# A change to a kernel

A Trainium2 kernel in raw Bass. Each change is traced through the code before it is run; then its result is given, and at the end why.

## The inputs

From the reference program:

~~~python
kernel_name = 'mk_adaln_ffn_d2_seqx_r8_12a081'
~~~

The reference program's inputs, by name, type and shape:

~~~text
x: float32 [8, 128, 512]
itok_B_2_6: int32 [8]
itok_B_0_23: int32 [8]
L0_cond_W_gate: float32 [1376, 512]
L0_cond_W_up: float32 [1376, 512]
L0_cond_W_down: float32 [512, 1376]
L0_cond_A_gate: float32 [1, 16, 16, 512]
L0_cond_B_gate: float32 [1, 16, 1376, 16]
L0_cond_A_up: float32 [1, 16, 16, 512]
L0_cond_B_up: float32 [1, 16, 1376, 16]
L0_cond_A_down: float32 [1, 16, 16, 1376]
L0_cond_B_down: float32 [1, 16, 512, 16]
L0_ffn_gate_w: float32 [1792, 512]
L0_ffn_gate_su: float32 [1792, 4]
L0_ffn_gate_sv: float32 [4, 512]
L0_ffn_up_w: float32 [1792, 512]
L0_ffn_up_su: float32 [1792, 4]
L0_ffn_up_sv: float32 [4, 512]
L0_ffn_down_w: float32 [512, 1792]
L0_ffn_down_su: float32 [512, 4]
L0_ffn_down_sv: float32 [4, 1792]
L1_cond_W: float32 [512, 512]
L1_cond_b: float32 [512]
L1_cond_lora_As: float32 [32, 512, 16]
L1_cond_lora_Bs: float32 [32, 16, 512]
L1_ffn_gate_q: int32 [1792, 512]
L1_ffn_gate_s: float32 [1792, 4]
L1_ffn_up_q: int32 [1792, 512]
L1_ffn_up_s: float32 [1792, 4]
L1_ffn_down_q: int32 [512, 1792]
L1_ffn_down_s: float32 [512, 14]
~~~

## The kernel

This version passes the check below. Parts that the changes do not touch are left out, as marked.

~~~python
from collections import namedtuple
from contextlib import ExitStack
import concourse.bass as bass
from concourse import mybir
F32 = mybir.dt.float32
F32R = mybir.dt.float32r
I32 = mybir.dt.int32
ALU = mybir.AluOpType
ACT = mybir.ActivationFunctionType
P = 128
H = 512
HK = H // P
TOK = 1024
CT = 512
CH = TOK // CT
NB = 8
BC = NB // CH
R = 16
RB = BC * R
# ... lines 20 to 25 left out
ACT_TILES = 7
# ... lines 27 to 33 left out
CUT = 6
# ... lines 35 to 37 left out
NBP = NKD + H // BP
# ... lines 39 to 44 left out
def plan_phases():
# ... lines 46 to 56 left out
    t0, g0, d0, m0, raw0 = 0, 0, 0, 0, [-16, 0]
    phases = []
    for name, kind, layer, part, tiles, first, loads, prep in steps:
# ... lines 60 to 71 left out
def plan_groups():
    gate_up = [("g", 0, "a"), ("g", 1, "v"), ("u", 0, "a"), ("g", 2, "v"), ("u", 1, "v"), ("u", 2, "a"), ("u", 3, "v"), ("g", 3, "v")]
    groups = []
    def add(n, name, k, by):
# ... lines 76 to 88 left out
def adaln_ffn(nc, d, out):
    phases = plan_phases()
    following = dict(zip(phases, phases[1:]))
# ... lines 92 to 94 left out
    with ExitStack() as ctx:
# ... lines 96 to 101 left out
        def sem(name):
            return ctx.enter_context(nc.semaphore(name))
        KB = 1024
# ... lines 105 to 111 left out
        xp = place("xp", [P, HK, TOK], F32, at["xp"])
# ... lines 113 to 131 left out
        x_hi, x_lo = ({n: place(f"x{n}_{part}", [P, HK // 2, CT], F32R, x_at[n] + 4 * KB * at_half) for n in x_at}
                      for at_half, part in enumerate(("hi", "lo")))
        x_total = {n: place(f"x{n}_total", [P, HK // 2, CT], F32, x_at[n] + 4 * KB) for n in (6, 4, 3, 1, 7)}
# ... lines 135 to 139 left out
        m2_copy, diff, part_sum, up0, gate0, gate1 = ([place(f"{name}_{s}", [P, CT], F32, spare[s][n]) for s in range(2)]
# ... lines 141 to 173 left out
        ps_gates, ps_ups, ps_downs = (ctx.enter_context(nc.psum_tensor(f"ps_{n}", [P, TOK], F32)) for n in ("gate", "up", "down"))
        ps_m = ctx.enter_context(nc.psum_tensor("ps_m", [P, WT], F32))
        ps_gate, ps_up, ps_down = ([ps[:, c * CT:(c + 1) * CT] for c in range(CH)] for ps in (ps_gates, ps_ups, ps_downs))
        group_banks = [ps_gates, ps_m, ps_downs, ps_ups]
        seven_banks = [(ps_up[0], ps_gate[1], ps_gate[0]), (ps_down[1], ps_down[0], ps_up[1])]
# ... lines 179 to 198 left out
        pack_hi_done, pack_step, pack_ready = sem("pack_hi_done"), sem("pack_step"), sem("pack_ready")
        m_ready = sem("m_ready")
        w_prod = sem("w_prod")
        w_hi_done, w_ready = sem("w_hi_done"), sem("w_ready")
        gate_ready, up_ready = sem("gate_ready"), sem("up_ready")
# ... lines 204 to 210 stand in the diff
        gate1_done, up0_done = sem("gate1_done"), sem("up0_done")
        base_done = sem("base_done")
        int_in = [sem(f"int_in{s}") for s in range(2)]
        int_done = sem("int_done")
# ... lines 215 to 221 left out
        sum_done = sem("sum_done")
        h_hi_done, h_ready = sem("h_hi_done"), sem("h_ready")
        t_sums, t_lo_rows, t_masked = sem("t_sums"), sem("t_lo_rows"), sem("t_masked")
        t_added, t_hi_done = sem("t_added"), sem("t_hi_done")
        t_hi_rows, t_lo_rows_done = sem("t_hi_rows"), sem("t_lo_rows_done")
        out_done = sem("out_done")
        def chunk(c):
            return slice(c * CT, (c + 1) * CT)
# ... lines 230 to 232 left out
            if ph.layer == "cond" and ph.part == 1 and isinstance(i, int) and 2 * i + jj == ph.tiles - 1:
# ... lines 234 to 254 left out
        def next_piece(ph, j):
            p = {"cond gate/up a": j + 2, "cond down a": CUT + j - 1, "cond gate/up b": CUT + j + 3}[ph.name]
            first, last = (3, CUT) if ph.name == "cond gate/up a" else (CUT, NBP)
# ... lines 258 to 286 left out
        def has_adapters(ph):
            return ph.name in ("cond down b", "cond1")
# ... lines 289 to 295 left out
        def tile_steps(eng, ph, step, in_loop=True, peeled=0):
# ... lines 297 to 305 left out
            for j in range(2 * looped, ph.tiles):
                if j + 1 < ph.tiles:
                    step(j // 2, j % 2, ph, j // 2, j % 2 + 1)
                else:
                    step(j // 2, j % 2, following.get(ph), 0, 0)
        def w_prod_count(ph, i, jj):
            return ph.m0 + 2 * i + jj + 1
        def h_seen(ph):
            return {"cond1": CH * HK}.get(ph.name, 0)
# ... lines 315 to 317 left out
        def is_seven(ph):
            return ph is not None and ph.layer == "ffn0" and ph.kind == "gate_up"
# ... lines 320 to 322 left out
            return (2, 6, 4, 3, 1, 5, 7) if q == 0 else (2, 3, 1, 4, 5, 6, 7)
        def seven_count(q, n):
            return 7 * q + seven_order(q).index(n) + 1
        def bank_before(q):
# ... lines 327 to 335 stand in the diff
            first = phases[0]
            if j == 1:
                slot_free(CH * 2)
                prepare(first, 1, 1)
            elif j > 2:
                slot_free(CH * j)
                prepare(*((first, (j + 1) // 2, (j + 1) % 2) if j + 1 < first.tiles else (following[first], 0, 0)))
# ... lines 343 to 353 left out
        def _(sp):
            def load_tile(ph, i, jj):
                s = slot(ph, jj, i)
                if not isinstance(i, int) or ph.t0 + 2 * i + jj > 2:
                    sp.wait_ge(w_ready, ph.t0 + 2 * i + jj - 2)
                elif ph.t0 + 2 * i + jj == 2:
                    sp.wait_ge(start_lo, started("w", 1))
                n = columns(ph)
                if ph.kind == "gate_up":
# ... lines 363 to 368 left out
                    sp.dma_start(w_raw[:, s, :], src[ds(f, 1)].rearrange("a p n -> (a p) n")).then_inc(raw_in[s], 16)
                    return
                o = 2 * i + jj
                if ph.layer == "cond":
                    src = d[("cond_dn_a", "cond_dn_b")[ph.part]]
                    main = src.shape[2]
                    sp.dma_start(w_raw[:, s, 0:main], src[o]).then_inc(raw_in[s], 16)
                    if ph.part:
                        sp.dma_start(w_raw[0:F0_TAIL, s, main:n], d["cond_dn_tail"][o]).then_inc(raw_in[s], 16)
                elif ph.layer == "cond1":
                    sp.dma_start(w_raw[:, s, 0:n], d["cond1_w"][o]).then_inc(raw_in[s], 16)
                else:
                    sp.dma_start(w_raw[:, s, 0:n], d["ffn0_dn"][ph.part, o]).then_inc(raw_in[s], 16)
            for n, item in enumerate(start):
                if n == 2:
                    sp.dma_start(ids0[:, :], d["ids0"]).then_inc(ids_in[0], 16)
                if item[0] == "w":
                    half = slice(item[1] * HK * P, (item[1] + 1) * HK * P)
                    sp.dma_start(w_raw[:, 0, half], d["cond_gu"][0][:, half]).then_inc(w_first_in[item[1]], 16)
                else:
                    _, c, k = item
                    sp.dma_start(xp[:, k, chunk(c)], d["x"][k][:, chunk(c)]).then_inc(x_in[c][k], 16)
            sp.wait_ge(ids_in[0], 16)
            for b in range(BC, NB):
                load_a_gu(sp, b)
            load_tile(phases[0], 0, 1)
            for b in range(BC, NB):
                load_b(sp, b, 0, b_in[b // BC])
            sp.dma_start(ids1[:, :], d["ids1"]).then_inc(ids_in[1], 16)
            for ph in phases:
                if ph.name == "cond1":
                    sp.dma_start(bias[:, :], d["cond1_b"]).then_inc(bias_in, 16)
                    sp.dma_start(s_down[:, :], d["ffn1_down_s"]).then_inc(s_in, 16)
                    sp.dma_start(s_group[:, :, :], d["ffn1_group_s"].rearrange("t p g -> p t g")).then_inc(s_in, 16)
                    for k in range(2):
# ... lines 404 to 410 stand in the diff
                    for j in range(2, 4):
                        load_tile(ph, j // 2, j % 2)
                    unloaded = 2
                pairs = ph.tiles // 2
                if ph.kind == "gate_up":
                    with sp.Fori(unloaded, pairs) as i:
                        load_tile(ph, i, 0)
                        load_tile(ph, i, 1)
                    if ph.tiles % 2:
                        load_tile(ph, pairs, 0)
                else:
                    for o in range(ph.tiles):
                        load_tile(ph, o // 2, o % 2)
            cond1 = named["cond1"]
            for n in range(2 * (ACT_TILES + HK)):
                part, j = divmod(n, ACT_TILES + HK)
                if n < 2:
                    sp.wait_ge(w_ready, cond1.t0 + HK - 2 + n)
                else:
                    sp.wait_ge(int_done, n - 1)
                src = d["ffn1_gu"][ACT_TILES * part + j] if j < ACT_TILES else d["ffn1_dn"][part, j - ACT_TILES]
                sp.dma_start(w_int[:, int_slot(n), 0:stored_columns(n)], src).then_inc(int_in[int_slot(n)], 16)
            for o in range(HK):
                for c in range(CH):
                    if o < HK - 1:
                        sp.wait_ge(out_sum, HK + o + 1)
                    else:
                        sp.wait_ge(last_sum, 2 * c + 2)
                    sp.dma_start(out[o][:, chunk(c)], xp[:, o, chunk(c)]).then_inc(out_done, 16)
            sp.wait_ge(out_done, 16 * CH * HK)
        @block.gpsimd
        def _(pool):
# ... lines 443 to 468 left out
                for v in range(4):
                    row = 32 * q + SR * v
                    pool.dma_start(pack_raw[row:row + SR, :], d["factors"][q]).then_inc(pack_in, 16)
            pool.wait_ge(up_ready, CH * CUT)
# ... lines 473 to 486 stand in the diff
                nc.gpsimd.tensor_tensor(low[:, pieces[1]].rearrange("p (r n) -> p r n", r=2), half[:, :, 0],
                                        half[:, 0:1, 1].to_broadcast([P, 2, 2 * P]), ALU.add).then_inc(w_summed, 1)
                nc.gpsimd.tensor_tensor(low[:, 12 * P:14 * P], raw[:, 4 * P:6 * P], raw[:, 6 * P:8 * P], ALU.add).then_inc(w_summed, 1)
                nc.gpsimd.tensor_tensor(low[:, 8 * P:12 * P], raw[:, 0:4 * P], raw[:, 4 * P:8 * P], ALU.subtract).then_inc(w_summed, 1)
            def seven_act_lo(ph, j, c):
                pool.wait_ge(act_hi_done, products_done(ph, j) + c + 1)
# ... lines 493 to 508 stand in the diff
                for j in range(ACT_TILES):
                    if j > 0:
                        seven_act_lo(ph, j - 1, 0)
                    if j + 1 < ACT_TILES:
# ... lines 513 to 517 left out
            pool.wait_ge(seven_done, 7 * 2 * ACT_TILES)
# ... lines 519 to 523 left out
            def unit_join(u):
                part, j = divmod(u, ACT_TILES)
                pool.wait_ge(dve_read, group_of[part * (ACT_TILES + HK) + j, "u", 3].ev)
                nc.gpsimd.tensor_tensor(up_sum[:, u % 3, :], up_sum[:, u % 3, :], up_more[:, u % 2, :], ALU.add).then_inc(up_done, 1)
            def unit_product(u):
                pool.wait_ge(gate_done, u + 1)
                pool.wait_ge(up_done, u + 1)
                gate = gate_sum[:, u % 4, chunk(1)]
                nc.gpsimd.tensor_tensor(gate, gate, up_sum[:, u % 3, chunk(1)], ALU.mult).then_inc(half_done[1], 1)
            def unit_lo(u):
                pool.wait_ge(unit_hi_done, u + 1)
                j = u % ACT_TILES
                nc.gpsimd.tensor_tensor(act_lo[:, j, :], gate_sum[:, u % 4, :], act_hi[:, j, :].bitcast(F32), ALU.subtract).then_inc(unit_ready, 1)
            def down_sums(part, o):
# ... lines 538 to 540 left out
                nc.gpsimd.tensor_tensor(here, here, down_more[m % 3][:, :], ALU.add).then_inc(more_added, 1)
                pool.wait_ge(more_added, m + 1)
                pool.wait_ge(dve_read, group_of[n, "d", 6].ev)
                nc.gpsimd.tensor_tensor(here, here, down_sum[:, m % 3, :], ALU.add).then_inc(out_sum, 1)
            def last_sums(n, m, o):
                here = xp[:, o, :]
                pool.wait_ge(dve_read, group_of[n, "d", 1].ev)
                nc.gpsimd.tensor_tensor(here, here, down_sum[:, m % 3, :], ALU.add).then_inc(more_added, 1)
                pool.wait_ge(more_added, m + 1)
                pool.wait_ge(dve_read, group_of[n, "d", 3].ev)
                for c in range(CH):
                    nc.gpsimd.tensor_tensor(here[:, chunk(c)], here[:, chunk(c)], down_more[m % 3][:, chunk(c)], ALU.add).then_inc(last_added, 1)
# ... lines 553 to 564 left out
        def _(act):
# ... lines 566 to 569 left out
                    act.wait_ge(m_ready, sum(p.tiles for p in phases if p.prep == "scale"))
# ... lines 571 to 641 left out
            def gate_up_hi(ph, i, jj, c):
                m = widths(ph, i, jj)
                act.wait_ge(prod_done, ph.g0 + CH * (2 * i + jj) + c + 1)
                nc.scalar.activation(act_hi[0:m, ds(2 * i + jj, 1), chunk(c)].rearrange("p a n -> p (a n)"),
                                     gated[0:m, c, :], ACT.Copy).then_inc(act_hi_done, 1)
# ... lines 647 to 650 left out
            def unit_hi(u):
                for c in range(CH):
                    act.wait_ge(half_done[c], u + 1)
                nc.scalar.activation(act_hi[:, u % ACT_TILES, :], gate_sum[:, u % 4, :], ACT.Copy).then_inc(unit_hi_done, 1)
            def scaled(g, out_):
                act.wait_ge(group_ready, g.m + 1)
                nc.scalar.activation(out_, group_bank(g)[:, :], ACT.Copy, scale=group_scale(g)).then_inc(act_read, 1)
# ... lines 658 to 673 left out
            def group_down(n, part, o):
# ... lines 675 to 680 left out
                scaled(group_of[n, "d", 2], down_more[m % 3][:, :])
                if o == 0:
                    unit_silu(last)
                if n + 2 < 2 * (ACT_TILES + HK):
# ... lines 685 to 701 stand in the diff
                    act.wait_ge(w_prod, w_prod_count(ph, 0, j))
                    if j == 0 and q > 0:
                        act.wait_ge(seven_done, 7 * q)
                    value = w_raw[:, s, 2 * P:6 * P]
                else:
                    act.wait_ge(w_summed, 3 * q + (1 if piece == 1 else 3))
                    value = w7_total[j % 2][:, pieces[piece]]
                done = w_hi_done if piece == 2 else piece_hi_done
                nc.scalar.activation(w7_hi[j % 2][:, pieces[piece]], value, ACT.Copy).then_inc(done, 1)
            def seven_act_hi(ph, j, c):
                act.wait_ge(prod_done, products_done(ph, j) + c + 1)
                value = (up0, gate1)[c][j % 2]
                nc.scalar.activation(act_hi[:, j, chunk(c)], value[:, :], ACT.Copy).then_inc(act_hi_done, 1)
            def seven_tile(ph, j, nxt):
# ... lines 716 to 723 stand in the diff
                    piece_hi(ph, j + 1, 0)
                    piece_hi(ph, j + 1, 1)
                act.wait_ge(seven_done, seven_count(q, 4))
                nc.scalar.activation(gate0[j % 2][:, :], bank[:, :], ACT.Silu).then_inc(gate0_silu, 1)
                if nxt is ph:
                    piece_hi(ph, j + 1, 2)
                else:
                    tile_hi(nxt, 0, 0)
                act.wait_ge(gate1_done, q + 1)
                nc.scalar.activation(gate1[j % 2][:, :], gate1[j % 2][:, :], ACT.Silu).then_inc(gate1_silu, 1)
                if nxt is not ph:
                    for c in range(CH):
                        seven_act_hi(ph, j, c)
            def down_tile(ph, o, chunks=range(CH)):
                for c in chunks:
                    if ph.name == "ffn0 down b":
                        act.wait_ge(sum_done, ph.d0 + CH * o + c + 1)
                        nc.scalar.activation(h_hi[:, o, chunk(c)], xp[:, o, chunk(c)], ACT.Copy).then_inc(h_hi_done, 1)
                    elif ph.name == "cond1":
                        act.wait_ge(sum_done, ph.d0 + CH * o + c + 1)
                        nc.scalar.activation(y_hi[:, o, chunk(c)], gated[:, c, :], ACT.Copy).then_inc(h_hi_done, 1)
            def small_t(base, scale):
                for c in range(CH):
                    act.wait_ge(t_sums, base + c + 1)
                    nc.scalar.activation(gated[0:RB, c, :], ps_m[RB:2 * RB, chunk(c)], ACT.Copy, scale=scale).then_inc(t_lo_rows, 1)
                for c in range(CH):
                    hi_of_t(base, c, 1)
            for item in start:
                if item[0] == "w":
                    half = slice(item[1] * HK * P, (item[1] + 1) * HK * P)
                    act.wait_ge(w_first_in[item[1]], 16)
                    nc.scalar.activation(w_hi[:, 0, half], w_raw[:, 0, half], ACT.Copy).then_inc(start_hi, 1)
                else:
                    _, c, k = item
                    act.wait_ge(x_in[c][k], 16)
                    nc.scalar.activation(h_hi[:, k, chunk(c)], xp[:, k, chunk(c)], ACT.Copy).then_inc(start_hi, 1)
            for c in range(CH):
                act.wait_ge(a_gu_in[c], 16 * BC)
                for g in range(2):
                    nc.scalar.activation(a_gu_hi[:, :, c, g], a_gu_raw[:, c * BC:(c + 1) * BC, :].rearrange(
                        "p b (k g r) -> p g k b r", g=2, r=R)[:, g], ACT.Copy).then_inc(a_gu_hi_done, 1)
# ... lines 765 to 772 left out
            for ph in phases:
                def step(i, jj, nxt, ni, njj, ph=ph):
# ... lines 775 to 789 left out
                    if ph.kind == "gate_up":
                        gate_up_tile(ph, i, jj)
                        if ph.layer == "cond":
                            between_tiles(ph, 2 * i + jj)
                    else:
                        down_tile(ph, 2 * i + jj)
                        if ph.name == "cond down a":
                            between_tiles(ph, 2 * i + jj)
                        if ph.name == "ffn0 down b" and jj + 2 * i in (1, 2):
# ... lines 799 to 802 left out
                def adapters_step(ph, o):
# ... lines 804 to 808 left out
                        tile_hi(ph, o // 2 + 1, o % 2)
                    if ph.name == "cond1":
                        down_tile(ph, o)
                        if o == HK - 2:
# ... lines 813 to 823 stand in the diff
                        hi_of_b(p)
                    if ph is phases[0] and j == 3:
                        hi_of_a_dn()
                    if ph is phases[0] and j == 4:
                        hi_of_pack()
                if ph.kind == "gate_up" and ph.d0 > 0:
                    act.wait_ge(down_ready, ph.d0)
                if ph.kind == "down":
                    def step_down(i, jj, nxt, ni, njj, ph=ph, step=step):
                        o = 2 * i + jj
                        if o == 0:
                            if ph.layer == "ffn0":
                                act.wait_ge(seven_done, 7 * ACT_TILES * (ph.part + 1))
                            elif ph.name != "cond1":
                                act.wait_ge(up_ready, ph.g0)
                            else:
                                act.wait_ge(down_ready, ph.d0)
                        elif not has_adapters(ph):
                            act.wait_ge(down_ready, ph.d0 + CH * o)
                        step(i, jj, nxt, ni, njj)
# ... lines 844 to 855 left out
        def _(dve):
# ... lines 857 to 861 left out
            def lo(out_, value, hi):
                return nc.vector.tensor_tensor(out_, value, hi.bitcast(F32), ALU.subtract)
            def tile_product(ph, i, jj):
                s, n = slot(ph, jj, i), columns(ph)
                dve.wait_ge(raw_in[s], raw_count(ph, i, jj))
                dve.wait_ge(m_ready, ph.m0 + 2 * i + jj + 1)
                nc.vector.tensor_tensor(w_raw[:, s, 0:n], w_raw[:, s, 0:n], ps_m[:, 0:n], ALU.mult).then_inc(w_prod, 1)
            def tile_lo(ph, i, jj):
                s, n = slot(ph, jj, i), slice(0, columns(ph))
                dve.wait_ge(w_hi_done, ph.t0 + 2 * i + jj)
                lo(w_lo[:, s, n], w_raw[:, s, n], w_hi[:, s, n]).then_inc(w_ready, 1)
            def lo_of_b(p):
                cols = piece_cols(p)
                dve.wait_ge(b_hi_done, p + 1)
                raw, hi = b_raw[quarter(3), :, cols], b_hi[quarter(3), p % 2, :, 0:cols.stop - cols.start]
                rows, to = piece_rows(p)
                lo(rows[quarter(1), :, to], raw, hi).then_inc(b_step, 1)
# ... lines 879 to 888 left out
            def lo_of_b1(pair):
                dve.wait_ge(b1_hi_done, pair + 1)
                raw, hi = b1_raw[quarter(3), pair, :], b1_hi[quarter(3), pair, :]
# ... lines 892 to 894 left out
            def lo_of_a1():
                for c in range(CH):
                    dve.wait_ge(a1_hi_done, c + 1)
                    hi, low = (a1[:, :, c, x * RB:(x + 1) * RB].rearrange("p k (b r) -> p k b r", r=R) for x in range(2))
                    lo(low, a1_raw[:, c * BC:(c + 1) * BC, :].rearrange("p b (k r) -> p k b r", r=R), hi).then_inc(a1_ready, 1)
            def lo_of_a_dn():
                n = 0
                for c in range(CH):
                    for rows, k0, k1 in ((P, 0, NKD - 1), (F0_TAIL, NKD - 1, NKD)):
                        n += 1
                        dve.wait_ge(a_dn_hi_done, n)
                        hi, low = (a_dn[0:rows, k0:k1, c, x * RB:(x + 1) * RB].rearrange("p k (b r) -> p k b r", r=R) for x in range(2))
# ... lines 907 to 957 left out
            def unit_product(u):
                dve.wait_ge(gate_done, u + 1)
                dve.wait_ge(up_done, u + 1)
                gate = gate_sum[:, u % 4, chunk(0)]
                nc.vector.tensor_tensor(gate, gate, up_sum[:, u % 3, chunk(0)], ALU.mult).then_inc(half_done[0], 1)
            def group_tile(n, u, begun):
                gate, up, more = gate_sum[:, u % 4, :], up_sum[:, u % 3, :], up_more[:, u % 2, :]
                dve.wait_ge(act_read, group_of[n, "g", 0].ea)
                added(group_of[n, "g", 1], gate).then_inc(dve_read, 1)
                dve.wait_ge(dve_read, group_of[n, "g", 1].ev)
                added(group_of[n, "g", 2], gate).then_inc(dve_read, 1)
                dve.wait_ge(act_read, group_of[n, "u", 0].ea)
                added(group_of[n, "u", 1], up).then_inc(dve_read, 1)
# ... lines 971 to 975 left out
                added(group_of[n, "g", 3], gate).then_inc(dve_read, 1)
# ... lines 977 to 993 left out
            def group_down_last(n, m, o):
                here = xp[:, o, :]
# ... lines 996 to 1000 left out
                added(group_of[n, "d", 5], down_last[:, :]).then_inc(dve_read, 1)
                dve.wait_ge(dve_read, group_of[n, "d", 5].ev)
                for c in range(CH):
                    added(group_of[n, "d", 6], down_last[:, chunk(c)], chunk(c)).then_inc(last_sum, 1)
# ... lines 1005 to 1018 stand in the diff
                    dve.wait_ge(w_hi_done, ph.t0 + j)
                else:
                    dve.wait_ge(piece_hi_done, 2 * q + piece + 1)
                value = w7_total[j % 2][:, cols] if piece else w_raw[:, s, 2 * P:6 * P]
                lo(w7_lo[j % 2][:, cols], value, w7_hi[j % 2][:, cols]).then_inc(w_ready if piece == 2 else piece_ready, 1)
            def seven_products(ph, j):
# ... lines 1025 to 1028 left out
                bank = seven_banks[j % 2][1]
                nc.vector.tensor_tensor(gate1[j % 2][:, :], gate1[j % 2][:, :], bank[:, :], ALU.mult).then_inc(prod_done, 1)
            def seven_gate1(ph, j):
                q = tile_of(ph, j)
                bank, more = (ps_down[0], part_sum[j % 2]) if q == 0 else (seven_banks[j % 2][0], diff[j % 2])
                if j > 1:
                    dve.wait_ge(act_ready, products_done(ph, j - 1))
                dve.wait_ge(seven_done, seven_count(q, 6))
                if q == 0:
                    dve.wait_ge(part_done, 1)
                nc.vector.tensor_tensor(gate1[j % 2][:, :], bank[:, :], more[:, :], ALU.add).then_inc(gate1_done, 1)
            def seven_tile(ph, j, nxt):
                q, (bank_a, bank_b, bank_c) = tile_of(ph, j), seven_banks[j % 2]
# ... lines 1042 to 1051 stand in the diff
                if nxt is ph:
                    piece_lo(ph, j + 1, 0)
                dve.wait_ge(diff_done, q + 1)
                dve.wait_ge(seven_done, seven_count(q, 1))
                nc.vector.tensor_tensor(e[:, :], bank_a[:, :], d[:, :], ALU.add).then_inc(part_done, 1)
                if q == 0:
                    seven_gate1(ph, j)
                if nxt is ph:
                    piece_lo(ph, j + 1, 1)
                dve.wait_ge(part_done, q + 1)
                dve.wait_ge(seven_done, seven_count(q, 5))
                nc.vector.tensor_tensor(e[:, :], e[:, :], bank_b[:, :], ALU.subtract).then_inc(rest_done, 1)
                if nxt is ph:
                    piece_lo(ph, j + 1, 2)
                else:
                    dve.wait_ge(act_ready, products_done(ph, j))
                    tile_lo(nxt, 0, 0)
                if q > 0:
                    seven_gate1(ph, j)
                dve.wait_ge(rest_done, q + 1)
                dve.wait_ge(seven_done, seven_count(q, 7))
# ... lines 1073 to 1080 stand in the diff
                    if ph.name == "cond down a":
                        nc.vector.tensor_copy(here, ps_down[c][:, :]).then_inc(sum_done, 1)
                    elif ph.name == "cond1":
                        if o > 0:
                            dve.wait_ge(h_ready, h_seen(ph) + CH * (o - 1) + c + 1)
                        nc.vector.tensor_scalar(gated[:, c, :], down_bank(ph, o, c)[:, :], bias[:, o:o + 1], None, ALU.add).then_inc(sum_done, 1)
                    else:
                        nc.vector.tensor_tensor(here, here, down_bank(ph, o, c)[:, :], ALU.add).then_inc(sum_done, 1)
                for c in range(CH):
                    here = xp[:, o, chunk(c)]
                    hs = h_seen(ph) + CH * o + c + 1
                    if ph.name == "ffn0 down b":
                        dve.wait_ge(h_hi_done, hs)
                        lo(h_lo[:, o, chunk(c)], here, h_hi[:, o, chunk(c)]).then_inc(h_ready, 1)
                    elif ph.name == "cond1":
                        dve.wait_ge(h_hi_done, hs)
                        lo(y_lo[:, o, chunk(c)], gated[:, c, :], y_hi[:, o, chunk(c)]).then_inc(h_ready, 1)
            def small_t(base, scale):
                n = base - CH
                for c in range(CH):
                    dve.wait_ge(t_lo_rows, n + c + 1)
                    nc.vector.scalar_tensor_tensor(out=gated[0:RB, c, :], in0=ps_m[0:RB, chunk(c)], scalar=scale,
                                                   in1=gated[0:RB, c, :], op0=ALU.mult, op1=ALU.add).then_inc(t_added, 1)
                    dve.wait_ge(t_added, n + c + 1)
# ... lines 1105 to 1108 left out
            for n, item in enumerate(start):
                dve.wait_ge(start_hi, n + 1)
                if item[0] == "w":
                    half = slice(item[1] * HK * P, (item[1] + 1) * HK * P)
                    lo(w_lo[:, 0, half], w_raw[:, 0, half], w_hi[:, 0, half]).then_inc(start_lo, 1)
                else:
                    _, c, k = item
                    lo(h_lo[:, k, chunk(c)], xp[:, k, chunk(c)], h_hi[:, k, chunk(c)]).then_inc(start_lo, 1)
# ... lines 1117 to 1135 left out
            for ph in phases:
# ... lines 1137 to 1140 left out
                def step(i, jj, nxt, ni, njj, ph=ph):
# ... lines 1142 to 1151 left out
                    elif is_seven(nxt):
                        for piece in range(3):
                            piece_lo(nxt, 0, piece)
                    elif nxt is not None:
                        tile_lo(nxt, ni, njj)
                    if ph.kind == "gate_up":
                        gate_up_tile(ph, i, jj)
                        if ph.layer == "cond":
                            between_tiles(ph, 2 * i + jj)
                    else:
                        down_tile(ph, 2 * i + jj)
                        if ph.name == "cond down a":
                            between_tiles(ph, 2 * i + jj)
                        if ph.name == "ffn0 down b" and jj + 2 * i in (1, 2):
# ... lines 1166 to 1169 left out
                def adapters_step(ph, o):
                    nxt = following.get(ph)
                    if o == 0:
                        tile_lo(ph, 0, 1)
# ... lines 1174 to 1192 stand in the diff
                        lo_of_b(p)
                    if ph is phases[0] and j == 3:
                        lo_of_a_dn()
                    if ph is phases[0] and j == 4:
                        pack_long_factors()
                    if ph is phases[0] and j == 5:
# ... lines 1199 to 1218 left out
        def _(pe):
# ... lines 1220 to 1244 left out
            def scales(ph, i, jj):
                n = ph.m0 + 2 * i + jj
                if not (isinstance(i, int) and n == 0):
                    pe.wait_ge(w_prod, n)
                else:
                    pe.wait_ge(pack_ready, 4)
                last = None
                if ph.kind == "gate_up":
                    for g in range(2):
                        for k in range(HK):
                            q = g * HK + k
                            last = nc.tensor.matmul(ps_m[:, q * P:(q + 1) * P], pack_short[:, g, k * P:(k + 1) * P],
                                                    pack_long[:, ds((ph.first + 2 * i + jj) * P, P)], start=True, stop=True)
                else:
                    o = 2 * i + jj
                    for k in range(k_count(ph)):
                        last = nc.tensor.matmul(ps_m[:, k * P:(k + 1) * P], pack_long[:, (ph.first + k) * P:(ph.first + k + 1) * P],
                                                pack_short[:, 2, o * P:(o + 1) * P], start=True, stop=True)
                last.then_inc(m_ready, 1)
            def gate_up_tile(ph, i, jj):
                s, m = slot(ph, jj, i), widths(ph, i, jj)
                pe.wait_ge(w_ready, ph.t0 + 2 * i + jj)
                for c in range(CH):
                    n = ph.g0 + CH * (2 * i + jj) + c
                    for g, (ps, read, ready) in enumerate(((ps_gate, silu_done, gate_ready), (ps_up, prod_done, up_ready))):
                        if not isinstance(i, int) or n >= CH:
                            pe.wait_ge(read, n - 3 if ph is phases[0] and 2 * i + jj == 2 else n - 1)
# ... lines 1272 to 1279 left out
            def seven_free(q, n):
                before = bank_before(q)
                if n == 2 and before is not None:
                    pe.wait_ge(up0_done, before + 1)
                elif n == 3 and before is not None:
                    pe.wait_ge(prod_done, products_done(named["cond1"], 0) - CH * (2 * ACT_TILES - before - 1))
                elif n == 1 and before is not None:
                    pe.wait_ge(gate1_done, before + 1)
                elif n == 4:
                    pe.wait_ge(m2_copied, q + 1)
                elif n == 5:
                    pe.wait_ge(diff_done, q + 1)
                elif n == 6 and q > 0:
                    pe.wait_ge(part_done, q + 1)
                elif n == 6:
                    pe.wait_ge(sum_done, named["cond down b"].d0 + CH * 2 + 1)
                elif n == 7:
                    pe.wait_ge(gate0_silu, q + 1)
            def seven_tile(ph, j):
                q, s, (bank_a, bank_b, bank_c) = tile_of(ph, j), j % 2, seven_banks[j % 2]
                banks = {2: bank_c, 4: bank_c, 7: bank_c, 3: bank_b, 5: bank_b, 1: bank_a, 6: ps_down[0] if q == 0 else bank_a}
                if j == 1:
                    pe.wait_ge(sum_done, ph.d0)
                if q == 1:
                    pe.wait_ge(gate1_done, 1)
                for n in seven_order(q):
                    if n == 2:
# ... lines 1307 to 1317 stand in the diff
                        last = nc.tensor.matmul(banks[n][:, :], w7_lo[s][:, cols], x_hi[n][:, k, :], start=False, stop=k == 1, skip_group_check=more)
                    last.then_inc(seven_done, 1)
            def gate_up_adapters(ps, m, ph, j, g, c):
                pe.wait_ge(t_hi_rows, c + 1)
# ... lines 1322 to 1324 left out
            def unit_base(ph, j, c):
                s = slot(ph, j, 0)
                for g, ps in enumerate(unit_banks(ph, 0, j, c)):
# ... lines 1328 to 1330 left out
                    last = sums(ps, P, s, g * HK * P, range(HK), lambda k, r, c=c: h_hi[:, k, chunk(c)],
                                lambda k, r, c=c: h_lo[:, k, chunk(c)], before=input_ready)
# ... lines 1333 to 1355 left out
            def group(g, hi, lo):
                bank, col = group_bank(g), (g.k + HK * (g.name == "u")) * P
# ... lines 1358 to 1362 left out
            def bank_free(g):
                if g.m < len(group_banks):
                    if g.m > 1:
                        pe.wait_ge(sum_done, named["cond1"].d0 + CH * (HK - 3 + g.m))
                    return
                before = groups[g.m - len(group_banks)]
                if before.by == "a":
                    pe.wait_ge(act_read, before.ea)
                else:
                    pe.wait_ge(dve_read, before.ev)
            def down_base(ph, o, c):
# ... lines 1374 to 1380 left out
                elif n >= 2:
                    pe.wait_ge(sum_done, n - 1 if o == 0 or not has_adapters(ph) else n - 3)
# ... lines 1383 to 1391 left out
                hi, lo = (h_hi, h_lo) if ph.layer == "cond1" else (act_hi, act_lo)
# ... lines 1393 to 1395 left out
            def down_adapters(ph, o, c):
                if ph.name == "cond1":
                    pe.wait_ge(b1_ready, PAIRS)
                    pe.wait_ge(t_hi_rows, 2 * CH + c + 1)
                    pe.wait_ge(t_lo_rows_done, 2 * CH + c + 1)
                    return adapters(down_bank(ph, o, c), P, b1_rows, o * P, 0, c)
                pe.wait_ge(b_ready, NBP)
                pe.wait_ge(t_hi_rows, CH + c + 1)
                pe.wait_ge(t_lo_rows_done, CH + c + 1)
                return adapters(down_bank(ph, o, c), P, b_down, o * P, 0, c)
            def t_of(ph, c):
                if ph.name == "cond down b":
# ... lines 1408 to 1413 left out
            def t_down(ph, c):
# ... lines 1415 to 1417 left out
                last = adapter_t(c, lambda k: a_dn[:, ph.first + k, c, :], ks, lambda k, r: act_hi[0:r, k, chunk(c)],
                                 lambda k, r: act_lo[0:r, k, chunk(c)], rows=lambda k: k_rows(ph, k), start=ph.part == 0, stop=ph.part == 1)
                if ph.part == 1:
                    last.then_inc(t_sums, 1)
            pe.wait_ge(warm_zero, 1)
            for n in range(WARM):
# ... lines 1424 to 1433 stand in the diff
                    if ph is phases[0] and 2 * i + jj == 1:
                        return
                    if is_seven(ph):
                        seven_tile(ph, 2 * i + jj)
# ... lines 1438 to 1442 left out
                    if not has_adapters(ph):
                        for c in range(CH):
                            down_base(ph, o, c).then_inc(down_ready, 1)
                        return
                    if o == 0:
                        if ph.name == "cond1":
                            down_base(ph, o, 0).then_inc(base_done, 1)
                        t_of(ph, 0)
                        if ph.name != "cond1":
                            down_base(ph, o, 0).then_inc(base_done, 1)
                        t_of(ph, 1)
                        down_base(ph, o, 1).then_inc(base_done, 1)
                        return
                    for c in range(CH):
# ... lines 1457 to 1464 stand in the diff
                if ph.name == "cond down a":
                    for c in range(CH):
                        t_down(ph, c)
            for g in groups:
# ... lines 1469 to 1480 left out
def _lay_out(i):
    import numpy as np
    def tiles(w, k, f):
# ... lines 1484 to 1487 left out
    def down(w, parts):
# ... lines 1489 to 1491 left out
    half = F1 // 2
# ... lines 1493 to 1546 left out
~~~

## The check

Each version is built for the chip and then run in the instruction-level simulator with its race detector on. The run must end, and the outputs must be finite and agree with the reference within bounds. A version can fail by a data race, a semaphore race, a deadlock, NaN or inf, wrong values, a read of memory that it has not written, or a refusal by the build. The simulator fills memory that was never written with NaN and refuses most reads of bytes that still belong to an earlier tile. The race detector takes semaphore waits and drains, with what follows from them, as order. Queue order serves between TensorE's matmuls and transposes, except in the row-tile case below; on another engine it does not order a compute instruction's write after an earlier compute instruction's read, whatever the distance. It also counts as data races, when nothing orders them, two engines on one PSUM bank and 32-partition quadrant, reads included; two matmuls from different row tiles of one tiling mode into one bank and quadrant; and two Pool instructions in which different Q7 cores both read or both write the same 16 partitions, the cores being counted from each operand's start partition. A wait on an engine's compute instruction covers its earlier compute instructions. Most reads of SBUF or PSUM bytes last written under another tensor's name are refused, padding included.

## Change 1, to the kernel above

~~~diff
--- before.py
+++ after.py
@@ -204,7 +204,7 @@
         silu_done, prod_done = sem("silu_done"), sem("prod_done")
         act_hi_done, act_ready = sem("act_hi_done"), sem("act_ready")
         down_ready = sem("down_ready")
-        x_summed, x3_done, x_hi_done, x_ready = sem("x_summed"), sem("x3_done"), sem("x_hi_done"), sem("x_ready")
+        x_summed, x_hi_done, x_ready = sem("x_summed"), sem("x_hi_done"), sem("x_ready")
         w_summed, piece_hi_done, piece_ready = sem("w_summed"), sem("piece_hi_done"), sem("piece_ready")
         seven_done, m2_copied, gate0_silu, gate1_silu = sem("seven_done"), sem("m2_copied"), sem("gate0_silu"), sem("gate1_silu")
         diff_done, part_done, rest_done = sem("diff_done"), sem("part_done"), sem("rest_done")
@@ -327,9 +327,17 @@
             return {0: None, 1: None, ACT_TILES: ACT_TILES - 1, ACT_TILES + 1: ACT_TILES - 2}.get(q, q - 2)
         def products_done(ph, j):
             return ph.g0 + CH * j
-        def x_block(half, c):
-            return xp[:, half * HK // 2:(half + 1) * HK // 2, chunk(c)]
-        x_order = (2, 6, 4, 3, 1, 5, 7)
+        x_pieces = ((2, None), (6, None), (4, 0), (3, 0), (1, 0), (5, 0), (7, 0), (4, 1), (3, 1), (1, 1), (5, 1), (7, 1))
+        x_sums = tuple(p for p in x_pieces if p[0] not in (2, 5))
+        def x_part(operand, k):
+            return operand[:, :, :] if k is None else operand[:, k, :]
+        def x_block(half, c, k=None):
+            start = half * HK // 2
+            return xp[:, start:start + HK // 2, chunk(c)] if k is None else xp[:, start + k, chunk(c)]
+        def x_value(n, k):
+            return x_block(n == 5, n == 5, k) if n in (2, 5) else x_part(x_total[n], k)
+        def x_count(n, k):
+            return x_pieces.index((n, k) if (n, k) in x_pieces else (n, None)) + 1
         def ready_together(ph, i, jj):
             return ph is phases[0] and 2 * i + jj < 2
         def first_phase_weights(prepare, j, slot_free=lambda count: None):
@@ -404,7 +412,7 @@
                         sp.dma_start(s_up[:, k, :], d["ffn1_up_s"][:, k * P:(k + 1) * P].rearrange("t p -> p t"),
                                      allow_slow_non_contiguous=True).then_inc(s_in, 16)
                 if ph.name == "ffn0 down a":
-                    sp.wait_ge(x_ready, len(x_order))
+                    sp.wait_ge(x_ready, len(x_pieces))
                     sp.dma_start(xp[:, :, :], d["x"].rearrange("k p n -> p k n")).then_inc(x_again, 16)
                 unloaded = 0
                 if ph is phases[0]:
@@ -473,14 +481,14 @@
             for b in range(NB):
                 load_b(pool, b, 1, b_again_in)
             pool.wait_ge(ids_in[1], 16)
-            def x_sum(out_, first, second, op):
-                nc.gpsimd.tensor_tensor(out_[:, :, :], first, second, op).then_inc(x_summed, 1)
             def seven_sums(ph, j):
                 q, s = tile_of(ph, j), slot(ph, j, 0)
                 raw, low = w_raw[:, s, :], w7_total[j % 2]
                 pool.wait_ge(w_prod, w_prod_count(ph, 0, j))
                 if j == 1:
                     pool.wait_ge(down_ready, ph.d0)
+                if q == 1:
+                    pool.wait_ge(x_ready, x_count(3, 1))
                 if q > 0:
                     pool.wait_ge(seven_done, 7 * (q if j == 0 else q - 1))
                 half = raw.rearrange("p (r h n) -> p r h n", r=2, h=2)
@@ -493,16 +501,8 @@
                 value = (up0, gate1)[c][j % 2]
                 nc.gpsimd.tensor_tensor(act_lo[:, j, chunk(c)], value[:, :], act_hi[:, j, chunk(c)].bitcast(F32),
                                         ALU.subtract).then_inc(act_ready, 1)
-            before = named["cond down b"]
-            pool.wait_ge(sum_done, before.d0 + 2 * CH)
-            x_sum(x_total[6], x_block(0, 0), x_block(0, 1), ALU.add)
             pool.wait_ge(b_ready, NBP)
             seven_sums(named["ffn0 gate/up a"], 0)
-            pool.wait_ge(sum_done, before.d0 + CH * HK - 1)
-            x_sum(x_total[4], x_block(1, 0), x_block(0, 0), ALU.subtract)
-            pool.wait_ge(sum_done, before.d0 + CH * HK)
-            x_sum(x_total[1], x_block(0, 0), x_block(1, 1), ALU.add)
-            x_sum(x_total[7], x_block(1, 0), x_block(1, 1), ALU.add)
             for ph in (named["ffn0 gate/up a"], named["ffn0 gate/up b"]):
                 if ph.part:
                     seven_sums(ph, 0)
@@ -685,17 +685,17 @@
                     integers(n + 2)
                 if m == 2 * HK - 1:
                     scaled(group_of[n, "d", 4], down_last[:, :])
-            def x_high(n):
+            def x_high(n, k):
                 if n == 2:
                     act.wait_ge(sum_done, named["cond down b"].d0 + CH + 1)
                 elif n == 5:
-                    act.wait_ge(sum_done, named["cond down b"].d0 + CH * HK)
-                elif n == 3:
-                    act.wait_ge(x3_done, 1)
-                else:
-                    act.wait_ge(x_summed, (6, 4, 1, 7).index(n) + 1)
-                value = {2: x_block(0, 0), 5: x_block(1, 1)}.get(n, x_total.get(n, xp)[:, :, :])
-                nc.scalar.activation(x_hi[n][:, :, :], value, ACT.Copy, scale=-1.0 if n == 7 else 1.0).then_inc(x_hi_done, 1)
+                    act.wait_ge(sum_done, named["cond down b"].d0 + CH * (3 + k))
+                else:
+                    act.wait_ge(x_summed, x_sums.index((n, k)) + 1)
+                nc.scalar.activation(x_part(x_hi[n], k), x_value(n, k), ACT.Copy, scale=-1.0 if n == 7 else 1.0).then_inc(x_hi_done, 1)
+            def m2_to_sbuf(q):
+                act.wait_ge(seven_done, seven_count(q, 2))
+                nc.scalar.activation(m2_copy[q % ACT_TILES % 2][:, :], seven_banks[q % ACT_TILES % 2][2][:, :], ACT.Copy).then_inc(m2_copied, 1)
             def piece_hi(ph, j, piece):
                 q, s = tile_of(ph, j), slot(ph, j, 0)
                 if piece == 0:
@@ -716,8 +716,8 @@
                 q, (_, _, bank) = tile_of(ph, j), seven_banks[j % 2]
                 if j > 0:
                     seven_act_hi(ph, j - 1, 0)
-                act.wait_ge(seven_done, seven_count(q, 2))
-                nc.scalar.activation(m2_copy[j % 2][:, :], bank[:, :], ACT.Copy).then_inc(m2_copied, 1)
+                if q > 0:
+                    m2_to_sbuf(q)
                 if j > 0:
                     seven_act_hi(ph, j - 1, 1)
                 if nxt is ph:
@@ -813,11 +813,18 @@
                             act.wait_ge(base_done, base_before(ph) + CH * (o + 1))
                             integers(0)
                         return
-                    for n in {1: (2,), 2: (6,), 3: (4, 5, 3, 1, 7)}.get(o, ()):
-                        x_high(n)
-                    if o == HK - 2:
-                        for piece in range(3):
-                            piece_hi(following[ph], 0, piece)
+                    if o == 1:
+                        piece_hi(following[ph], 0, 0)
+                        x_high(2, None)
+                        piece_hi(following[ph], 0, 1)
+                        x_high(6, None)
+                        piece_hi(following[ph], 0, 2)
+                    if o == 3:
+                        for n, k in x_pieces[2:9]:
+                            x_high(n, k)
+                        m2_to_sbuf(0)
+                        for n, k in x_pieces[9:]:
+                            x_high(n, k)
                 def between_tiles(ph, j):
                     p = next_piece(ph, j)
                     if p is not None:
@@ -1005,14 +1012,20 @@
                     dve.wait_ge(last_added, c + 1)
                     dve.wait_ge(last_sum, 2 * c + 1)
                     nc.vector.tensor_tensor(here[:, chunk(c)], here[:, chunk(c)], down_last[:, chunk(c)], ALU.add).then_inc(last_sum, 1)
-            def x_low(n):
-                dve.wait_ge(x_hi_done, (2, 6, 4, 5, 3, 1, 7).index(n) + 1)
-                value = {2: x_block(0, 0), 5: x_block(1, 1)}.get(n, x_total.get(n, xp)[:, :, :])
+            def x_sum(n, k):
+                c_of = {6: ((0, 0), (0, 1)), 4: ((1, 0), (0, 0)), 3: ((0, 1), (1, 1)), 1: ((0, 0), (1, 1)), 7: ((1, 0), (1, 1))}
+                first, second = (x_block(half, c, k) for half, c in c_of[n])
+                tiles = 2 * CH if n == 6 else CH * (2 + k) + (1 if n == 4 else CH)
+                dve.wait_ge(sum_done, named["cond down b"].d0 + tiles)
+                nc.vector.tensor_tensor(x_part(x_total[n], k), first, second, ALU.subtract if n in (3, 4) else ALU.add).then_inc(x_summed, 1)
+            def x_low(n, k):
+                dve.wait_ge(x_hi_done, x_count(n, k))
+                low, value, hi = x_part(x_lo[n], k), x_value(n, k), x_part(x_hi[n], k)
                 if n == 7:
-                    nc.vector.scalar_tensor_tensor(out=x_lo[n][:, :, :], in0=value, scalar=-1.0, in1=x_hi[n][:, :, :].bitcast(F32),
+                    nc.vector.scalar_tensor_tensor(out=low, in0=value, scalar=-1.0, in1=hi.bitcast(F32),
                                                    op0=ALU.mult, op1=ALU.subtract).then_inc(x_ready, 1)
                 else:
-                    lo(x_lo[n][:, :, :], value, x_hi[n][:, :, :]).then_inc(x_ready, 1)
+                    lo(low, value, hi).then_inc(x_ready, 1)
             def piece_lo(ph, j, piece):
                 q, s, cols = tile_of(ph, j), slot(ph, j, 0), pieces[piece]
                 if piece == 2:
@@ -1042,10 +1055,10 @@
                 d, e = diff[j % 2], part_sum[j % 2]
                 if j > 0:
                     seven_products(ph, j - 1)
-                if nxt is ph:
+                if nxt is not ph:
+                    tile_product(nxt, 0, 0)
+                elif q > 0:
                     tile_product(ph, 0, j + 1)
-                else:
-                    tile_product(nxt, 0, 0)
                 dve.wait_ge(m2_copied, q + 1)
                 dve.wait_ge(seven_done, seven_count(q, 3))
                 nc.vector.tensor_tensor(d[:, :], bank_b[:, :], m2_copy[j % 2][:, :], ALU.subtract).then_inc(diff_done, 1)
@@ -1073,8 +1086,8 @@
                 nc.vector.tensor_tensor(up0[j % 2][:, :], bank_c[:, :], e[:, :], ALU.add).then_inc(up0_done, 1)
                 if nxt is not ph:
                     seven_products(ph, j)
-            def down_tile(ph, o):
-                for c in range(CH):
+            def down_tile(ph, o, chunks=range(CH)):
+                for c in chunks:
                     n = ph.d0 + CH * o + c
                     here = xp[:, o, chunk(c)]
                     dve.wait_ge(down_ready, n + 1)
@@ -1174,19 +1187,38 @@
                         small_t(*small_t_of(ph))
                     if o + 2 < HK:
                         tile_lo(ph, o // 2 + 1, o % 2)
-                    if o == HK - 2 and nxt is not None:
+                    if ph.name == "cond1" or o == 0:
+                        down_tile(ph, o)
+                    elif o == 1:
                         tile_product(nxt, 0, 0)
-                    down_tile(ph, o)
-                    if ph.name == "cond1":
-                        return
-                    if o == HK - 1:
-                        dve.wait_ge(sum_done, ph.d0 + CH * HK)
-                        nc.vector.tensor_tensor(x_total[3][:, :, :], x_block(0, 1), x_block(1, 1), ALU.subtract).then_inc(x3_done, 1)
-                    for n in {1: (2,), 2: (6,), 3: (4, 3, 1, 5, 7)}.get(o, ()):
-                        x_low(n)
-                    if o == HK - 2:
-                        for piece in range(3):
+                        down_tile(ph, o)
+                        x_sum(6, None)
+                        x_low(2, None)
+                    elif o == 2:
+                        down_tile(ph, o, (0,))
+                        x_low(6, None)
+                        for piece in range(2):
                             piece_lo(nxt, 0, piece)
+                        x_sum(4, 0)
+                        down_tile(ph, o, (1,))
+                        piece_lo(nxt, 0, 2)
+                        for n in (3, 1, 7):
+                            x_sum(n, 0)
+                    else:
+                        x_low(4, 0)
+                        down_tile(ph, o, (0,))
+                        x_sum(4, 1)
+                        for n in (3, 1, 5, 7):
+                            x_low(n, 0)
+                        x_low(4, 1)
+                        down_tile(ph, o, (1,))
+                        x_sum(3, 1)
+                        x_sum(1, 1)
+                        x_low(3, 1)
+                        tile_product(nxt, 0, 1)
+                        x_sum(7, 1)
+                        for n in (1, 5, 7):
+                            x_low(n, 1)
                 def between_tiles(ph, j):
                     p = next_piece(ph, j)
                     if p is not None:
@@ -1307,11 +1339,11 @@
                         pe.wait_ge(piece_ready, 2 * q + 2)
                     elif n == (6 if q == 0 else 5):
                         pe.wait_ge(w_ready, ph.t0 + j)
-                    if q == 0:
-                        pe.wait_ge(x_ready, x_order.index(n) + 1)
                     seven_free(q, n)
                     more = n in (4, 5, 7) or n == 6 and q > 0
                     for k in range(HK // 2):
+                        if q == 0:
+                            pe.wait_ge(x_ready, x_count(n, k))
                         cols = slice(seven_cols(n) + k * P, seven_cols(n) + (k + 1) * P)
                         nc.tensor.matmul(banks[n][:, :], w7_hi[s][:, cols], x_hi[n][:, k, :], start=not more and k == 0, stop=False, skip_group_check=more)
                         nc.tensor.matmul(banks[n][:, :], w7_hi[s][:, cols], x_lo[n][:, k, :], start=False, stop=False, skip_group_check=more)
@@ -1424,10 +1456,11 @@
                 nc.tensor.matmul(ps_m[:, 0:CT], warm[:, 0:P], warm[:, :], start=n == 0, stop=n == WARM - 1)
             for ph in phases:
                 def step(i, jj, nxt, ni, njj, ph=ph):
-                    if nxt is not None and nxt.prep == "scale" and not has_adapters(ph):
+                    if nxt is not None and nxt.prep == "scale" and not has_adapters(ph) and (ph.name, 2 * i + jj) != ("ffn0 gate/up a", 0):
                         scales(nxt, ni, njj)
-                    if ph.name == "cond down b" and 2 * i + jj == HK - 2:
-                        scales(following[ph], 0, 0)
+                    if ph.name == "cond down b" and 2 * i + jj in (1, HK - 1):
+                        pe.wait_ge(t_added, CH)
+                        scales(following[ph], 0, 2 * i + jj == HK - 1)
                     if ph is phases[0] and 2 * i + jj == 0:
                         first_tiles(ph)
                         return
@@ -1457,8 +1490,11 @@
                         down_base(ph, o, c).then_inc(base_done, 1)
                         if o > 1:
                             down_adapters(ph, o, c).then_inc(down_ready, 1)
+                        elif c == 0 and ph.name == "cond down b":
+                            for half in range(CH):
+                                down_adapters(ph, 0, half).then_inc(down_ready, 1)
                     if o == 1:
-                        for oo in range(2):
+                        for oo in range(ph.name == "cond down b", 2):
                             for c in range(CH):
                                 down_adapters(ph, oo, c).then_inc(down_ready, 1)
                 tile_steps(pe, ph, step, in_loop=False)
~~~

### Trace

1. The hunks in order.
 - Semaphores: `x3_done` goes.
 - Helpers: `x_pieces` has 12 entries and `x_sums` 9. `x_block` gains `k`; `x_part`, `x_value` and `x_count` are new.
 - SP: the `xp` reload waits for `x_ready` 12.
 - Pool: the x sums and their `sum_done` waits go; `q == 1` waits on `x_ready`.
 - ACT: `x_high(n, k)` and `m2_to_sbuf` are new; the first seven tile's pieces move to o=1, and the m2 copy of q=0 moves into o=3.
 - DVE: `x_sum`, `x_low(n, k)`, the split `down_tile`, and an earlier `tile_product` for tiles 0 and 1.
 - PE: `x_ready` per k, `scales` at o=1 and o=3, and the o=0 adapters moved up; `ps_m` is touched.

2. Counting orders. `x_sums` is (6),(4,0),(3,0),(1,0),(7,0),(4,1),(3,1),(1,1),(7,1). DVE issues 6 at o=1; (4,0) and then (3,0),(1,0),(7,0) at o=2; (4,1),(3,1),(1,1),(7,1) at o=3. These match. ACT issues 2 and 6 at o=1, then `x_pieces[2:9]`, then `x_pieces[9:]`: the tuple order. DVE lows run 2 | 6 | (4,0), 3,1,5,7 of k=0, (4,1) | (3,1), then 1,5,7 of k=1: the tuple order too. Each of the three counters is raised by one engine, so no wait can be met by a foreign increment.

3. Are the `sum_done` thresholds right for the data? Let D be cond down b's d0.
 - x 2 needs rows 0,1 of chunk 0, the third sum: D+3 = `CH + 1`.
 - (6) waits D+4. (4,0) reads `xp[:,2]` and `xp[:,0]` of chunk 0 and waits D+5.
 - (3,0),(1,0),(7,0) wait D+6. (4,1) waits D+7.
 - (3,1),(1,1),(7,1) wait D+8. (5,k) waits D+6 and D+8.
 All match the writes in `down_tile`. The signs are kept: 3 and 4 subtract with the same operand order, and 7 keeps its -1 scale.

4. `x_total[n]` and `x_lo[n]` share bytes at `x_at[n] + 4 KB`. Does a piecewise overwrite break the name rule? Each k is 512 fp32 = 2 KiB, so the k=0 and k=1 bytes are disjoint. For (3,0): DVE writes x_total, ACT reads it after `x_summed`, and DVE rewrites the bytes as x_lo after `x_hi_done` 4. PE reads them after `x_ready` 4. `x_sum(3, 1)` then writes only the k=1 bytes. In-place subtraction at identical addresses has no shifted overlap. DVE reading its own sum is ordered through `x_summed`, ACT and `x_hi_done`, so the Trainium skill's same-engine read-after-write warning is met.

5. `ps_m`. At o=1 PE runs `pe.wait_ge(t_added, CH)` and `scales(..., False)`. `small_t` has `n = base - CH`; t rows of this phase are numbered from CH (`CH + c + 1` in `down_adapters`), so n=0 and `t_added` reaches 2 exactly after this phase's DVE reads of `ps_m`. ACT's read comes before each of those through `t_lo_rows`. At o=3 `scales(..., True)` waits for `w_prod` m0+1, DVE's `tile_product(nxt, 0, 0)` at o=1, so that read is over. In ffn0 gate/up a, step 0 skips `scales`, and step 1 does tile 2 after `w_prod` m0+2. DVE's `elif q > 0` skips the matching product. Each tile has one scale and one product.

6. Does any cycle form? PE o=1 needs `t_added`, from DVE's o=0 `small_t`, which precedes DVE's `down_tile(0)`. That one waits for `down_ready` D+1, which PE now gives after `down_base(1, 0)`; its weights were made low by `tile_lo(ph, 0, 1)` at DVE o=0. The adapters go o=0 c=0, o=0 c=1, then `range(True, 2)` = o=1, so `down_ready` stays in tile order. DVE o=1 then waits for m_ready, which PE has already issued.

7. ACT at o=1: piece 0 needs `w_prod`; x 2 needs D+3; piece 1 needs `w_summed` 1; x 6 needs `x_summed` 1; piece 2 needs `w_summed` 3. Pool's `seven_sums` for tile 0 waits only for `b_ready` and `w_prod`, both given before `down_tile(1)`. DVE o=2 consumes x 6 and pieces 0 to 2 afterwards. `tile_hi` and `tile_lo` of tile 3 come earlier in o=1, so `w_hi_done` and `w_ready` keep their meaning.

8. ACT at o=3 blocks in `m2_to_sbuf(0)` on `seven_done` 1. PE reaches n=2 after its own o=3 adapters, needing `x_ready` 1 and the ready pieces. DVE is by then at or before `x_low(1, 1)` (x_hi_done 10), which ACT supplies after the copy. PE's later waits are 3 and 8 for n=4, 4 and 9 for n=3, 5 and 10 for n=1: all reachable. `tile_product(nxt, 0, 1)` needs m_ready m0+2 from PE o=3 and a load gated by the low part of tile 2, done at o=0. No cycle appears.

9. PSUM banks. `x_ready` used to cover all of cond down b by n=3. Now n=1's own first wait is `x_ready` 5, given by `x_low(1, 0)` after `down_tile(ph, o, (0,))` at o=3, and n=3's wait for `x_ready` 9, given by `x_low(3, 1)`, comes before it. That DVE wait covers the earlier chunk-0 read, so if `ps_up[0]` held that tile it is free. n=6 on `ps_down[0]` has D+5 in `seven_free`. `ps_up[1]` is first used at j=1, behind `sum_done` ph.d0. n=4 waits for `m2_copied` 1 before adding into `ps_gate[0]`. `down_bank` is not printed, but both candidate chunk banks are covered.

10. Removed Pool waits. Is anything Pool writes now too early? `w7_total[0]` is written after `w_prod`, which follows `small_t` and m_ready. For q=1 Pool keeps `down_ready` ph.d0, plus `x_ready` 9, which `w_prod` of tile 1 already implies by DVE order. The `xp` reload waits for `x_ready` 12, behind every ACT and DVE reader; Pool no longer reads `xp`.

11. Among the earlier writes: x 4 of k=0 is now written after D+5 and x 3, 1, 5 and 7 of k=0 after D+6, while PE may still run o=3 of cond down b; `w7_total[0]` and the high pieces of tile 0 move from o=2 to o=1; m2_copy[0] moves before the last x highs. What shares these bytes stands in the left-out placement lines, so this cannot be settled; no printed line shows a clash.

12. Legality. `x_block(n == 5, n == 5, k)` gives integer slices from booleans; `xp[:, 2 + k, ...]` is the 2-D form used elsewhere. All new operands are fp32 or F32R in SBUF with equal shapes.

13. Every printed count, order and bank closes. The riskiest new access is PE's n=1 write to `ps_up[0]`, closed by `pe.wait_ge(x_ready, x_count(n, k))`. What remains is a possible data race through shared SBUF bytes for the earlier k=0 pieces. The forecast is a pass.

Verdict before the run: it passes the check (chance of passing: 77 in 100).

### Result

The version passed the check. It also gave the right result on a Trainium2 chip.

## Why change 1 passed

A near version failed with a data race:

~~~text
PsumBankConflict: PSUM bank conflict (core 0): PE WRITE(ps_m) and the earlier DVE READ(ps_m) both use PSUM bank 6, partitions 0-31, and nothing orders them: the earlier instruction is DVE instruction #157 and engine PE is only synchronized with DVE instructions through #155.
[cut]
~~~

From that version to this one:

~~~diff
--- before.py
+++ after.py
@@ -1460,4 +1460,5 @@
                         scales(nxt, ni, njj)
                     if ph.name == "cond down b" and 2 * i + jj in (1, HK - 1):
+                        pe.wait_ge(t_added, CH)
                         scales(following[ph], 0, 2 * i + jj == HK - 1)
                     if ph is phases[0] and 2 * i + jj == 0:
~~~

The change moves the first ffn0 `scales` from step 2 to step 1 of cond down b, ahead of that step's adapters. `scales` writes `ps_m`, which DVE's `small_t` reads as `ps_m[0:RB, chunk(c)]` (RB = 64, so partitions 0-31 are included).

In the starting kernel `scales` stood at `HK - 2`, after step 1's `down_adapters`, whose waits on `t_hi_rows` and `t_lo_rows_done` likely carried the order. Now only `pe.wait_ge(t_added, CH)` orders it: CH is 2, one increment for each chunk's `scalar_tensor_tensor`. ACT's reads of `ps_m` come earlier through `t_lo_rows`.

The near version lacks that line alone. Its message names PE's write to `ps_m` against DVE read #157 in bank 6, partitions 0-31, with PE synchronized only through #155. Read #157 is likely chunk 0's `scalar_tensor_tensor`. The wait inside `scales` does not help: for this tile it is `pack_ready` 4 if m0 is 0 and `w_prod` m0 otherwise, and the message shows PE synchronized no later than #155.

The deciding rule, that two engines need an order on one bank and 32-partition quadrant, stands in the check and in the message. The Trainium skill's PSUM page supports it, calling such overlap a `PSUM_COLLISION` error. The near version's effect on a chip is not run.

The trace in hindsight. The forecast was right. Step 5 decided it: it tied `t_added` 2 to the end of this phase's DVE reads of `ps_m`, the very pair in the near version's message. Step 13 ranked the n=1 write to `ps_up[0]` as riskier, a ranking and not an error.

One detail of step 8 is false: the load of ffn0 tile 1 waits for `w_ready` t0 - 1. Tile 0 of the first phase is not counted there, so that is the low part of cond down b's tile 3, done at DVE o=1, and not of tile 2 at o=0. It still comes before `tile_product(nxt, 0, 1)` at o=3, so no cycle follows. Step 5's n=0 rests on `small_t_of`, which is left out; it was inferred from `CH + c + 1`. Steps 9 and 11 rest on the unprinted `down_bank` and placement lines. The pass leaves no simulator fault from the earlier writes of the k=0 pieces, the doubt of step 11, and the chip run gave right results.

To carry over. When a matmul into a reused PSUM tensor is moved ahead of other work on TensorE, check which later waits had ordered it behind another engine's reads, and that a new wait counts the last of those reads.
